# Prefetch of the mixing-weight rows in the last FFN phase: per-buffer load semaphores and an unrolled SP load/store loop

A Trainium2 kernel in raw Bass, reviewed for correctness before it was run.

## The reference

~~~python
import numpy as np
import jax
import jax.numpy as jnp
def _softmax(x, axis=-1):
    return jax.nn.softmax(x, axis=axis)
def _gelu(x):
    return jax.nn.gelu(x, approximate=True)
def _silu(x):
    return jax.nn.silu(x)
def _sigmoid(x):
    return jax.nn.sigmoid(x)
def _layernorm(x, axis=-1, eps=1e-05):
    m = jnp.mean(x, axis=axis, keepdims=True)
    v = jnp.var(x, axis=axis, keepdims=True)
    return (x - m) / jnp.sqrt(v + eps)
def _scatter_add(tgt, idx, src, axis=0):
    return tgt.at[idx].add(src)
def _segment_sum(src, seg, n):
    return jax.ops.segment_sum(src, seg, n)
kernel_name = 'mk_sandwich_d2_jaxref_r8_3f8e07'
def setup_inputs(seed: int=0):
    np.random.seed(seed)
    _w = jnp.asarray
    def _L0_attn_setup():
        import jax, jax.numpy as jnp
        import numpy as np
        D_MODEL = 128
        NUM_HEADS = 16
        HEAD_DIM = D_MODEL // NUM_HEADS
        SCALE = HEAD_DIM ** (-0.5)
        key = jax.random.key(seed)
        k1, k2, k3, k4 = jax.random.split(key, 4)
        B, N = (4, 256)
        x = jax.random.normal(k1, (B, N, D_MODEL), dtype=jnp.float32)
        w_qkv = jax.random.normal(k2, (3 * D_MODEL, D_MODEL), dtype=jnp.float32) * D_MODEL ** (-0.5)
        w_proj = jax.random.normal(k3, (D_MODEL, D_MODEL), dtype=jnp.float32) * D_MODEL ** (-0.5)
        b_proj = jax.random.normal(k4, (D_MODEL,), dtype=jnp.float32) * 0.02
        return {'x': x, 'w_qkv': w_qkv, 'w_proj': w_proj, 'b_proj': b_proj}
    _L0_attn_in = _L0_attn_setup()
    def _L0_ffn_setup():
        import jax, jax.numpy as jnp
        import numpy as np
        B, S, H, E = (2, 1024, 128, 8)
        SCALE = 0.5
        key = jax.random.key(seed)
        k1, k2 = jax.random.split(key)
        x = jax.random.normal(k1, (B, S, H), dtype=jnp.float32)
        gate_w = jax.random.normal(k2, (E, H), dtype=jnp.float32) * 0.02
        coeff = SCALE * (1.0 + 0.05 * jnp.arange(E, dtype=jnp.float32))
        expert_w = coeff[:, None, None] * jnp.eye(H, dtype=jnp.float32)
        return {'x': x, 'gate_w': gate_w, 'expert_w': expert_w}
    _L0_ffn_in = _L0_ffn_setup()
    def _L1_attn_setup():
        import jax, jax.numpy as jnp
        import numpy as np
        B, S, IN_DIM, D_MODEL, NUM_HEADS = (4, 256, 128, 128, 16)
        HEAD_DIM = D_MODEL // NUM_HEADS
        CAUSAL = True
        NEG = -9000000000000000.0
        def _xavier(key, shape):
            fan_out, fan_in = shape
            limit = (6.0 / (fan_in + fan_out)) ** 0.5
            return jax.random.uniform(key, shape, jnp.float32, -limit, limit)
        key = jax.random.key(seed)
        ks = jax.random.split(key, 5)
        x = jax.random.normal(ks[0], (B, S, IN_DIM), jnp.float32)
        Wq = _xavier(ks[1], (D_MODEL, IN_DIM))
        Wk = _xavier(ks[2], (D_MODEL, IN_DIM))
        Wv = _xavier(ks[3], (D_MODEL, IN_DIM))
        Wo = _xavier(ks[4], (D_MODEL, D_MODEL))
        bq = jnp.zeros((D_MODEL,), jnp.float32)
        bk = jnp.zeros((D_MODEL,), jnp.float32)
        bv = jnp.zeros((D_MODEL,), jnp.float32)
        bo = jnp.zeros((D_MODEL,), jnp.float32)
        return {'x': x, 'Wq': Wq, 'bq': bq, 'Wk': Wk, 'bk': bk, 'Wv': Wv, 'bv': bv, 'Wo': Wo, 'bo': bo}
    _L1_attn_in = _L1_attn_setup()
    def _L1_ffn_setup():
        import jax, jax.numpy as jnp
        import numpy as np
        B, S, H = (2, 128, 128)
        E, F = (8, 512)
        GATE_TEMP = 0.1
        key = jax.random.key(seed)
        ks = jax.random.split(key, 6)
        s_h = 1.0 / np.sqrt(H)
        s_f = 1.0 / np.sqrt(F)
        return {'hidden_states': jax.random.normal(ks[0], (B, S, H), dtype=jnp.float32), 'w_router': jax.random.normal(ks[1], (H, E), dtype=jnp.float32) * s_h, 'w_gating': jax.random.normal(ks[2], (H, E), dtype=jnp.float32) * s_h, 'w_gate': jax.random.normal(ks[3], (E, H, F), dtype=jnp.float32) * s_h, 'w_up': jax.random.normal(ks[4], (E, H, F), dtype=jnp.float32) * s_h, 'w_down': jax.random.normal(ks[5], (E, F, H), dtype=jnp.float32) * s_f}
    _L1_ffn_in = _L1_ffn_setup()
    _d = {'L0_attn_x': _L0_attn_in['x'], 'L0_attn_w_qkv': _L0_attn_in['w_qkv'], 'L0_attn_w_proj': _L0_attn_in['w_proj'], 'L0_attn_b_proj': _L0_attn_in['b_proj'], 'L0_ffn_gate_w': _L0_ffn_in['gate_w'], 'L0_ffn_expert_w': _L0_ffn_in['expert_w'], 'L1_attn_Wq': _L1_attn_in['Wq'], 'L1_attn_bq': _L1_attn_in['bq'], 'L1_attn_Wk': _L1_attn_in['Wk'], 'L1_attn_bk': _L1_attn_in['bk'], 'L1_attn_Wv': _L1_attn_in['Wv'], 'L1_attn_bv': _L1_attn_in['bv'], 'L1_attn_Wo': _L1_attn_in['Wo'], 'L1_attn_bo': _L1_attn_in['bo'], 'L1_ffn_w_router': _L1_ffn_in['w_router'], 'L1_ffn_w_gating': _L1_ffn_in['w_gating'], 'L1_ffn_w_gate': _L1_ffn_in['w_gate'], 'L1_ffn_w_up': _L1_ffn_in['w_up'], 'L1_ffn_w_down': _L1_ffn_in['w_down']}
    _x0 = _d['L0_attn_x']
    _d['L0_attn_x'] = jax.random.normal(jax.random.fold_in(jax.random.key(seed), 1), (1, 2048, 128), dtype=_x0.dtype)
    del _x0
    return _d
def reference(L0_attn_x, L0_attn_w_qkv, L0_attn_w_proj, L0_attn_b_proj, L0_ffn_gate_w, L0_ffn_expert_w, L1_attn_Wq, L1_attn_bq, L1_attn_Wk, L1_attn_bk, L1_attn_Wv, L1_attn_bv, L1_attn_Wo, L1_attn_bo, L1_ffn_w_router, L1_ffn_w_gating, L1_ffn_w_gate, L1_ffn_w_up, L1_ffn_w_down):
    def _L0_attn_ref(x, w_qkv, w_proj, b_proj):
        import jax, jax.numpy as jnp
        import numpy as np
        D_MODEL = 128
        NUM_HEADS = 16
        HEAD_DIM = D_MODEL // NUM_HEADS
        SCALE = HEAD_DIM ** (-0.5)
        B, N, C = x.shape
        qkv = jnp.einsum('bnc,dc->bnd', x, w_qkv)
        qkv = qkv.reshape(B, N, 3, NUM_HEADS, HEAD_DIM)
        qkv = jnp.transpose(qkv, (2, 0, 3, 1, 4))
        q, k, v = (qkv[0], qkv[1], qkv[2])
        q = q * SCALE
        attn = jnp.einsum('bhnd,bhmd->bhnm', q, k)
        attn = jax.nn.softmax(attn, axis=-1)
        out = jnp.einsum('bhnm,bhmd->bhnd', attn, v)
        out = jnp.transpose(out, (0, 2, 1, 3)).reshape(B, N, C)
        return jnp.einsum('bnc,dc->bnd', out, w_proj) + b_proj
    def _L0_ffn_ref(x, gate_w, expert_w):
        import jax, jax.numpy as jnp
        import numpy as np
        B, S, H, E = (2, 1024, 128, 8)
        SCALE = 0.5
        scores = jnp.einsum('bsh,eh->bse', x, gate_w)
        chosen = jnp.argmax(scores, axis=-1)
        onehot = jax.nn.one_hot(chosen, gate_w.shape[0], dtype=x.dtype)
        expert_out = jnp.einsum('bsh,efh->bsef', x, expert_w)
        return x + jnp.einsum('bsef,bse->bsf', expert_out, onehot)
    def _L1_attn_ref(x, Wq, bq, Wk, bk, Wv, bv, Wo, bo):
        import jax, jax.numpy as jnp
        import numpy as np
        B, S, IN_DIM, D_MODEL, NUM_HEADS = (4, 256, 128, 128, 16)
        HEAD_DIM = D_MODEL // NUM_HEADS
        CAUSAL = True
        NEG = -9000000000000000.0
        def _xavier(key, shape):
            fan_out, fan_in = shape
            limit = (6.0 / (fan_in + fan_out)) ** 0.5
            return jax.random.uniform(key, shape, jnp.float32, -limit, limit)
        batch, seq, _ = x.shape
        q = x @ Wq.T + bq
        k = x @ Wk.T + bk
        v = x @ Wv.T + bv
        def split(t):
            return t.reshape(batch, seq, NUM_HEADS, HEAD_DIM).transpose(0, 2, 1, 3)
        q, k, v = (split(q), split(k), split(v))
        scores = jnp.einsum('bhqd,bhkd->bhqk', q, k) / jnp.sqrt(jnp.float32(HEAD_DIM))
        if CAUSAL:
            mask = jnp.tril(jnp.ones((seq, seq), bool))
            scores = jnp.where(mask, scores, jnp.float32(NEG))
        attn = jax.nn.softmax(scores, axis=-1)
        out = jnp.einsum('bhqk,bhkd->bhqd', attn, v)
        out = out.transpose(0, 2, 1, 3).reshape(batch, seq, D_MODEL)
        return out @ Wo.T + bo
    def _L1_ffn_ref(hidden_states, w_router, w_gating, w_gate, w_up, w_down):
        import jax, jax.numpy as jnp
        import numpy as np
        B, S, H = (2, 128, 128)
        E, F = (8, 512)
        GATE_TEMP = 0.1
        x = hidden_states
        router_probs = jax.nn.softmax(jnp.einsum('bsh,he->bse', x, w_router), axis=-1)
        gate_weights = jax.nn.softmax(jnp.einsum('bsh,he->bse', x, w_gating) / GATE_TEMP, axis=-1)
        g = jnp.einsum('bsh,ehf->ebsf', x, w_gate)
        u = jnp.einsum('bsh,ehf->ebsf', x, w_up)
        h = jax.nn.silu(g) * u
        expert_out = jnp.einsum('ebsf,efh->ebsh', h, w_down)
        cw = router_probs * gate_weights
        cw = cw / (jnp.sum(cw, axis=-1, keepdims=True) + 1e-09)
        out = jnp.einsum('ebsh,bse->bsh', expert_out, cw)
        return out
    x = L0_attn_x
    x = x + _layernorm(_L0_attn_ref(_layernorm(x, axis=-1), L0_attn_w_qkv, L0_attn_w_proj, L0_attn_b_proj), axis=-1)
    x = x + _layernorm(_L0_ffn_ref(_layernorm(x, axis=-1), L0_ffn_gate_w, L0_ffn_expert_w), axis=-1)
    x = x + _layernorm(_L1_attn_ref(_layernorm(x, axis=-1), L1_attn_Wq, L1_attn_bq, L1_attn_Wk, L1_attn_bk, L1_attn_Wv, L1_attn_bv, L1_attn_Wo, L1_attn_bo), axis=-1)
    x = x + _layernorm(_L1_ffn_ref(_layernorm(x, axis=-1), L1_ffn_w_router, L1_ffn_w_gating, L1_ffn_w_gate, L1_ffn_w_up, L1_ffn_w_down), axis=-1)
    return x
_drawn_inputs = setup_inputs
def setup_inputs(seed=0):
    import zlib
    import numpy as np
    out = dict(_drawn_inputs(seed))
    spreads = {'L1_attn_bq': (0.0, 0.1),
     'L1_attn_bk': (0.0, 0.1),
     'L1_attn_bv': (0.0, 0.1),
     'L1_attn_bo': (0.0, 0.1)}
    factors = {}
    for name, (base, spread) in spreads.items():
        noise = np.random.default_rng([zlib.crc32(name.encode()), seed]).standard_normal(out[name].shape)
        drawn = base * np.exp(spread * noise) if base else spread * noise
        out[name] = jnp.asarray(drawn.astype(out[name].dtype))
    for name, factor in factors.items():
        out[name] = (out[name] * factor).astype(out[name].dtype)
    return out
~~~

## The kernel before

This version passed the check below.

Parts that the change does not touch are left out, as marked.

~~~python
import concourse.bass as bass
from concourse import mybir
from contextlib import ExitStack
FP32 = mybir.dt.float32
BF16 = mybir.dt.bfloat16
ALU = mybir.AluOpType
ACT = mybir.ActivationFunctionType
AX = mybir.AxisListType
P = 128
N = 2048
NT = N // P
C = 512
NC = N // C
TC = C // P
H = 16
HD = P // H
SCALE = HD ** -0.5
NE = 8
F = 512
FB = F // P
LN_EPS = 1e-5
MASKED = -9e15
GATE_TEMP = 0.1
PARTS = 3
ROWS = PARTS * PARTS * HD
NAT_ROWS = 96
SHIFT_ROW = 96
T_ROWS = SHIFT_ROW + PARTS
# ... lines 29 to 38 left out
def sandwich(nc, x_in, w_qkv, w_proj, b_proj, gate_w, expert_w, Wq, bq, Wk, bk, Wv, bv, Wo, bo,
             w_router, w_gating, w_gate, w_up, w_down, out):
    ctx = ExitStack()
    with ctx:
        def sb(name, shape, dt=FP32):
            return ctx.enter_context(nc.sbuf_tensor(name, shape, dt))
        sems = {}
        def sem(name):
            if name not in sems:
                sems[name] = ctx.enter_context(nc.semaphore(name))
            return sems[name]
        X = sb("X", [P, NT, P])
        XN = sb("XN", [P, NT, P])
        XT = sb("XT", [P, N])
        ON = sb("ON", [P, NT, P])
# ... lines 54 to 57 left out
        WT = sb("WT", [P, 16, P])
# ... lines 59 to 91 left out
        A = sb("A", [P, 20480])
        V = A[:, 0:2048].rearrange("p (t h d) -> p t h d", t=NT, h=H)
        VH = [A[:, 2048 + 512 * s:2560 + 512 * s].rearrange("p (t d) -> p t d", t=NT)
              for s in range(2)]
        QS = [A[:, 8192 + 1024 * s:8192 + 1024 * (s + 1)].bitcast(BF16) for s in range(2)]
        KS = [A[:, 10240 + 1024 * s:10240 + 1024 * (s + 1)].bitcast(BF16) for s in range(2)]
        QP = A[:, 12288:15360].bitcast(BF16).rearrange("p (a n) -> p a n", a=PARTS)
        KP = A[:, 15360:18432].bitcast(BF16).rearrange("p (a n) -> p a n", a=PARTS)
        QF = [A[:, 18432 + C * i:18432 + C * (i + 1)] for i in range(2)]
        QR = [A[:, 19456 + C * i:19456 + C * (i + 1)] for i in range(2)]
# ... lines 102 to 104 left out
        CWB = [A[:, 4096 * i:4096 * (i + 1)].rearrange("p (e n) -> p e n", e=NE) for i in range(2)]
        HB = [A[:, 8192 + C * i:8192 + C * (i + 1)] for i in range(4)]
        SG = [A[:, 10240 + C * i:10240 + C * (i + 1)] for i in range(4)]
        XC = [A[:, 12288 + C * i:12288 + C * (i + 1)] for i in range(2)]
        Wd = A[:, 16384:20480].rearrange("p (k h) -> p k h", h=P)
        W_Q, W_K, W_V, W_O = (0, 4), (1, 5), (2, 6), (3, 7)
        W_E = 8
        PS = ctx.enter_context(nc.psum_tensor("PS", [P, 8 * C], FP32))
        def bank(i, n=1):
            return PS[:, i * C:(i + n) * C]
        QD = [nc.dram_tensor(f"q_parts{l}", (PARTS, P, N), BF16, kind="Internal").ap() for l in range(2)]
        KD = [nc.dram_tensor(f"k_parts{l}", (PARTS, P, N), BF16, kind="Internal").ap() for l in range(2)]
        CD = nc.dram_tensor("cw_rows", (NE, N), FP32, kind="Internal").ap()
# ... lines 118 to 125 left out
        def hold_wait():
            nc.vector.tensor_copy(held[:, 1:2], held[:, 0:1])
        def dve_norm(dve, src, ready=None):
            hold_wait()
            for t in range(TC):
# ... lines 131 to 136 left out
            var_chain.n += 1
            nc.vector.tensor_scalar(var_eps[:, :], mv[:, :, 1], LN_EPS, None, ALU.add).then_inc(var_chain.sem, 1)
            std_chain.n += 1
            dve.wait_ge(std_chain.sem, std_chain.value())
            dve_link(dve, nc.vector.reciprocal(rstd[:, :], std[:, :]))
        def dve_scale(dst, src, t):
            return nc.vector.tensor_scalar(dst, src, mv[:, t, 0:1], rstd[:, t:t + 1],
                                           ALU.subtract, ALU.mult)
# ... lines 145 to 150 left out
        def tile_of(buf, c, t):
            return buf[:, c * TC + t, :]
        def chunk_of(buf, c):
            return buf[:, bass.ds(c * TC, TC), :]
        def cols(c, t=0, n=C):
# ... lines 156 to 172 left out
        ORDER = [[0, 1, 2, 3], [0, 3, 1, 2]]
        LEAD = 2
        def max_items(l, c):
            items = []
            for t in range(TC):
                n = N if l == 0 else (TC * c + t + 1) * P
                for s, k0 in enumerate(range(0, n, 2 * C)):
                    pieces = []
# ... lines 181 to 185 left out
        SLOTS = [[2, 2, 2, 2], [1, 1, 2, 2]]
        STEPS = [sum(key_tiles(l, c) for c in range(NC)) for l in range(2)]
        ITEMS = [sum(len(max_items(l, c)) for c in range(NC)) for l in range(2)]
        def units(l, pair_first, pair_last):
# ... lines 190 to 193 left out
            for j in range(2 * NC):
                c = order[j % NC]
                v = j + LEAD
                ahead = None if pair_last and v >= 2 * NC else (v // NC, order[v % NC], item0[v])
                res.append((j, j // NC, c, step, ahead))
                step += key_tiles(l, c)
# ... lines 200 to 203 left out
        def m_pos(l, c):
            return 8 if key_tiles(l, c) > 8 else key_tiles(l, c)
        class Turn:
            def __init__(self, l, g):
# ... lines 208 to 216 left out
        def pairs(eng, l, body):
            body(Turn(l, 0), True, False)
            with eng.Fori(1, H // 2 - 1) as g:
                body(Turn(l, g), False, False)
            body(Turn(l, H // 2 - 1), False, True)
        def asem(l, name):
            return sem(f"{name}{l}")
        def pe_max_item(pe, l, T, s, c, r, item):
# ... lines 225 to 229 left out
            for n, (k, w, diag) in enumerate(pieces):
                dst = PS[:, (at + n) * C:(at + n) * C + w]
                ins = nc.tensor.matmul(dst, q, KS[s % 2][0:NAT_ROWS, k:k + w], start=True, stop=not diag)
                if diag:
                    ins = nc.tensor.matmul(dst[:, w - P:w], identb[:, :], mask_nat[:, :], start=False, stop=True)
            ins.then_inc(asem(l, "max_scores"), 1)
        def pe_max_transpose(pe, l, T, v):
            pe.wait_ge(asem(l, "max_parts_ready"), T.units(v + 1))
            dst = PS[0:PARTS * TC, (6 + v % 2) * C:(6 + v % 2) * C + P // 2].bitcast(BF16)
            nc.tensor.transpose(dst, max_parts[:, v % 2, :, :].rearrange("p a t -> p (a t)"),
                                identb[:, :]).then_inc(asem(l, "max_rows"), 1)
        def pe_attention(pe, l):
# ... lines 242 to 251 left out
            def body(T, first, last):
                for j, s, c, step0, ahead in units(l, first, last):
                    nk = key_tiles(l, c)
                    items = max_items(l, ahead[1]) if ahead else []
                    opos, _ = o_pos(l, c, len(items))
                    mpos = m_pos(l, c)
# ... lines 258 to 261 left out
                    def scores(i):
# ... lines 263 to 265 left out
                        if i == 0:
                            pe.wait_ge(asem(l, "max_shift"), T.units(j + 1) * 48)
                        q0 = P * (i - (nk - TC)) if l == 1 and i >= nk - TC else 0
                        dst = PS[:, (4 + n % 2) * C + q0:(5 + n % 2) * C]
                        diag = l == 1 and i >= nk - TC
                        ins = nc.tensor.matmul(dst, KS[s][0:T_ROWS, i * P:(i + 1) * P],
                                               QS[s][0:T_ROWS, c * C + q0:(c + 1) * C], start=True, stop=not diag)
                        if diag:
                            ins = nc.tensor.matmul(dst[:, 0:P], identb[:, :], mask_t[:, :], start=False, stop=True)
                        ins.then_inc(asem(l, "scores_t"), 1)
                    def weigh(i):
# ... lines 277 to 280 left out
                        diag = l == 1 and i >= nk - TC
                        q0 = P * (i % TC) if diag and c > 0 else 0
                        src = probs_diag[:, i % TC, q0:C] if diag else probs[:, n % 4, :]
                        g = i % TC
                        nc.tensor.matmul(PS[32 * g:32 * g + 32, ob + q0:ob + C], VH[s][:, i, :], src,
                                         start=i < TC, stop=i >= nk - TC,
                                         skip_group_check=True).then_inc(asem(l, "weighed"), 1)
# ... lines 288 to 291 left out
                    for i in range(nk + 2):
                        if i == opos and has_o:
                            pe.wait_ge(asem(l, "o_copied"), T.units(j))
                            for t in range(TC):
                                ins = nc.tensor.transpose(
                                    PS[:, (6 + (j + 1) % 2) * C + t * P:(6 + (j + 1) % 2) * C + (t + 1) * P],
                                    o_sb[:, (j + 1) % 2, t * P:(t + 1) * P], ident[:, :])
# ... lines 299 to 312 left out
            for t in range(TC):
                ins = nc.tensor.transpose(PS[:, 7 * C + t * P:7 * C + (t + 1) * P],
                                          o_sb[:, 1, t * P:(t + 1) * P], ident[:, :])
            ins.then_inc(asem(l, "o_transposed"), 1)
        def act_o_copy(act, l, T, j):
            n = sum(key_tiles(l, ORDER[l][u % NC]) for u in range(j + 1)) if j >= 0 else 0
            act.wait_ge(asem(l, "weighed"), T.steps(n))
            if not (isinstance(T.g, int) and T.g == 0 and j < 2):
                act.wait_ge(asem(l, "o_used"), T.units(j - 1))
            nc.scalar.copy(o_sb[:, j % 2, :], bank(6 + j % 2)).then_inc(asem(l, "o_copied"), 1)
        def act_max_copy(act, l, T, v):
            act.wait_ge(asem(l, "max_rows"), T.units(v + 1))
            if not (isinstance(T.g, int) and T.g == 0 and v < 2):
                act.wait_ge(asem(l, "max_shift"), T.units(v - 1) * 48)
            src = PS[0:PARTS * TC, (6 + v % 2) * C:(6 + v % 2) * C + P // 2].bitcast(BF16)
            nc.scalar.copy(max_row[0:PARTS * TC, v % 2, :], src).then_inc(asem(l, "max_row_copied"), 1)
        def act_attention(act, l):
            act_max_copy(act, l, Turn(l, 0), 0)
            def body(T, first, last):
                for j, s, c, step0, ahead in units(l, first, last):
                    nk = key_tiles(l, c)
                    for i in range(nk):
# ... lines 335 to 344 left out
                        elif not (first and n < 4):
                            act.wait_ge(asem(l, "weighed"), T.steps(n - 3))
                        q0 = P * (i % TC) if diag else 0
                        dst = probs_diag[:, i % TC, q0:C] if diag else probs[:, n % 4, :]
                        nc.scalar.activation(dst, PS[:, (4 + n % 2) * C + q0:(5 + n % 2) * C], ACT.Exp,
                                             scale=SCALE).then_inc(asem(l, "exp_done"), 1)
# ... lines 351 to 366 left out
        MAX_LINKS = 4
# ... lines 368 to 374 left out
        def dve_output(dve, l, T, j, s, c):
            dve.wait_ge(asem(l, "o_transposed"), T.units(j + 1))
            if not (isinstance(T.g, int) and T.g == 0 and j == 0):
                dve.wait_ge(asem(l, "o_used"), T.units(j))
            src = bank(6 + j % 2).rearrange("p (t g d) -> p t d g", t=TC, g=4)
            dve_link(dve, nc.vector.tensor_reduce(osum[:, :, :], src[:, :, 0:HD + 1, :], AX.X, ALU.add))
            dve_link(dve, nc.vector.reciprocal(oinv[:, :], osum[:, :, HD]))
            dst = ON[:, c * TC:(c + 1) * TC, bass.ds(T.heads(s) * HD, HD)]
            nc.vector.tensor_tensor(dst, osum[:, :, 0:HD], oinv[:, :].unsqueeze(2).broadcast_to((P, TC, HD)),
                                    ALU.mult).then_inc(asem(l, "o_used"), 1)
        OUT_LINKS = 2
        def dve_attention(dve, l):
# ... lines 387 to 394 left out
            def body(T, first, last):
                for j, s, c, step0, ahead in units(l, first, last):
                    items = max_items(l, ahead[1]) if ahead else []
                    _, before = o_pos(l, c, len(items))
                    pj = j - 1
                    for n in range(len(items) + 1):
                        if n == before and not (first and j == 0):
                            dve_output(dve, l, T, pj, pj // NC if pj >= 0 else -1, ORDER[l][pj % NC])
                        if n < len(items):
                            dve_reduce(dve, l, T, j + LEAD, ahead[2] + n, items[n])
# ... lines 405 to 409 left out
            turns = H // 2 - 2
            with dve.Fori(1, H // 2 - 1) as g:
                base = link_chain.n
                link_chain.n -= per
# ... lines 414 to 429 left out
        OPERANDS = 2 * PARTS * 16
        def sp_operands(sp, l, head, s):
            for a in range(PARTS):
                rows = slice(a * PARTS * HD, (a + 1) * PARTS * HD)
                q = bass.AP(QD[l].tensor, head * (HD * N) + a * P * N, [[0, PARTS], [N, HD], [1, N]])
                k = bass.AP(KD[l].tensor, head * (HD * N), [[P * N, PARTS], [N, HD], [1, N]])
                sp.dma_start(QS[s][rows, :], q).then_inc(asem(l, "operands"), 16)
                sp.dma_start(KS[s][rows, :], k).then_inc(asem(l, "operands"), 16)
# ... lines 438 to 456 left out
        def dve_front(dve, l):
            with loop(dve, [link_chain, var_chain, std_chain], [3, 1, 1]) as c:
                dve_norm(dve, lambda t: tile_of(X, c, t))
                for t in range(TC):
                    ins = dve_scale(tile_of(XN, c, t), tile_of(X, c, t), t)
                ins.then_inc(sem(f"xn_ready{l}"), 1)
            with loop(dve, [link_chain], [6]) as c:
                for i, parts in ((0, QP), (1, KP)):
                    dve.wait_ge(sem(f"qk_biased{l}"), c * 2 + (i + 1))
# ... lines 466 to 470 left out
                dve.wait_ge(sem(f"v_ready{l}"), c + 1)
                dst = V[:, bass.ds(c * TC, TC), :, 0:HD]
                src = bank(3).rearrange("p (t h d) -> p t h d", t=TC, h=H)
                if l == 0:
                    ins = nc.vector.tensor_copy(dst, src)
                else:
                    b = bias_bc[:, 1, :].rearrange("p (h d) -> p h d", h=H).unsqueeze(1).broadcast_to((P, TC, H, HD))
                    ins = nc.vector.tensor_tensor(dst, src, b, ALU.add)
                ins.then_inc(sem(f"v_taken{l}"), 1)
        def pe_transposes(src, b):
            for t in range(TC):
                ins = nc.tensor.transpose(PS[:, b * C + t * P:b * C + (t + 1) * P], src(t), ident[:, :])
            return ins
        def pe_front(pe, l):
            for c in range(NC):
# ... lines 486 to 489 left out
                for i, w in ((0, W_Q[l]), (1, W_K[l])):
                    pe.wait_ge(sem(f"qk_biased{l}"), c * 2)
                    nc.tensor.matmul(bank(1 + i), WT[:, w, :], XT[:, cols(c)], start=True, stop=True)\
                        .then_inc(sem(f"qk_ready{l}"), 1)
                pe.wait_ge(sem(f"v_taken{l}"), c)
                for t in range(TC):
                    ins = nc.tensor.matmul(PS[:, 3 * C + t * P:3 * C + (t + 1) * P], XT[:, cols(c, t, P)],
                                           WT[:, W_V[l], :], start=True, stop=True)
                ins.then_inc(sem(f"v_ready{l}"), 1)
        def act_front(act, l):
            with loop(act, act_norms, [1, 1]) as c:
                act_std(act)
            with act.Fori(0, NC) as c:
                act.wait_ge(sem(f"x_transposed{l}"), c + 1)
                nc.scalar.copy(XT[:, cols(c)], bank(0)).then_inc(sem(f"xt_ready{l}"), 1)
                for i in range(2):
                    act.wait_ge(sem(f"qk_ready{l}"), c * 2 + (i + 1))
                    act.wait_ge(sem(f"parts_ready{l}"), c * 2)
                    if l == 0:
                        ins = nc.scalar.copy(QF[i], bank(1 + i))
                    else:
                        ins = nc.scalar.activation(QF[i], bank(1 + i), ACT.Identity, bias=bias_qk[:, i:i + 1])
                    ins.then_inc(sem(f"qk_biased{l}"), 1)
        def sp_front(sp, l):
            with sp.Fori(0, NC) as c:
                for i, (parts, dst) in enumerate(((QP, QD[l]), (KP, KD[l]))):
                    sp.wait_ge(sem(f"parts_ready{l}"), c * 2 + (i + 1))
                    sp.dma_start(dst[:, :, cols(c)].rearrange("a p n -> p a n"), parts[:, :, cols(c)])\
                        .then_inc(sem(f"parts_stored{l}"), 16)
        def pe_project(pe, l):
            pe.wait_ge(asem(l, "o_used"), H * NC)
            for c in range(NC):
# ... lines 522 to 525 left out
                for t in range(TC):
                    ins = nc.tensor.matmul(PS[:, C + t * P:C + (t + 1) * P], XT[:, cols(c, t, P)],
                                           WT[:, W_O[l], :], start=True, stop=True)
                ins.then_inc(sem(f"y_ready{l}"), 1)
        def act_project(act, l):
            with loop(act, act_norms, [1, 1]) as c:
                act.wait_ge(sem(f"ot_transposed{l}"), c + 1)
                nc.scalar.copy(XT[:, cols(c)], bank(0)).then_inc(sem(f"ot_ready{l}"), 1)
                act_std(act)
        def dve_project(dve, l):
            bias = bias_bc[:, 0 if l == 0 else 2, :].unsqueeze(1).broadcast_to((P, TC, P))
            with loop(dve, [link_chain, var_chain, std_chain], [5, 1, 1]) as c:
                dve.wait_ge(sem(f"y_ready{l}"), c + 1)
                ins = nc.vector.tensor_tensor(chunk_of(XN, c), bank(1).rearrange("p (t n) -> p t n", t=TC), bias,
                                              ALU.add)
                ins.then_inc(sem(f"y_taken{l}"), 1)
# ... lines 542 to 544 left out
        def dve_residual(dve, c):
            for t in range(TC):
                ins = dve_scale(tile_of(XN, c, t), tile_of(XN, c, t), t)
            dve_link(dve, ins)
            dve_link(dve, nc.vector.tensor_tensor(chunk_of(X, c), chunk_of(X, c), chunk_of(XN, c), ALU.add))
        def dve_pick(dve):
            with loop(dve, [link_chain, var_chain, std_chain], [3, 1, 1]) as c:
                dve_norm(dve, lambda t: tile_of(X, c, t))
                for t in range(TC):
                    ins = dve_scale(tile_of(XN, c, t), tile_of(X, c, t), t)
                ins.then_inc(sem("pick_xn"), 1)
            with loop(dve, [link_chain, var_chain, std_chain], [4 + 2 * TC + 5, 1, 1]) as c:
                dve.wait_ge(sem("pick_scores"), c + 1)
                s = bank(1)[:, 0:TC * NE].rearrange("p (t e) -> p t e", t=TC)
# ... lines 559 to 579 left out
        def pe_pick(pe):
            for c in range(NC):
# ... lines 582 to 586 left out
                for t in range(TC):
                    ins = nc.tensor.matmul(PS[:, C + t * NE:C + (t + 1) * NE], XT[:, cols(c, t, P)], gateT[:, :],
                                           start=True, stop=True)
                ins.then_inc(sem("pick_scores"), 1)
                for t in range(TC):
                    if t >= 2:
                        pe.wait_ge(sem("pick_taken"), c * TC + (t - 1))
                    else:
                        pe.wait_ge(sem("pick_taken"), c * TC)
                    for i in range(2):
                        w = WT[:, W_E + 4 * i:W_E + 4 * (i + 1), :].rearrange("p e f -> p (e f)")
                        ins = nc.tensor.matmul(bank(2 + 2 * (t % 2) + i), XT[:, cols(c, t, P)], w, start=True, stop=True)
                    ins.then_inc(sem("pick_experts"), 1)
        def act_pick(act):
            with loop(act, act_norms, [1, 1]) as c:
                act_std(act)
            with loop(act, act_norms, [1, 1]) as c:
                act.wait_ge(sem("pick_transposed"), c + 1)
                nc.scalar.copy(XT[:, cols(c)], bank(0)).then_inc(sem("pick_xt"), 1)
                act_std(act)
        def dve_mix(dve):
            with loop(dve, [link_chain, var_chain, std_chain], [3, 1, 1]) as c:
                dve_norm(dve, lambda t: tile_of(X, c, t))
                for t in range(TC):
                    ins = dve_scale(tile_of(XN, c, t), tile_of(X, c, t), t)
                ins.then_inc(sem("mix_xn"), 1)
            dve.wait_ge(sem("mix_logits"), NC)
            def bc(v):
                return v.unsqueeze(3).broadcast_to((P, NT, 2, NE))
            lg = bank(1)[:, 0:NT * 2 * NE].rearrange("p (t k e) -> p t k e", t=NT, k=2)
            dve_link(dve, nc.vector.tensor_reduce(lred[:, :, :], lg, AX.X, ALU.max))
            nc.vector.tensor_tensor(logit[:, :, :, :], lg, bc(lred[:, :, :]), ALU.subtract).then_inc(sem("mix_shifted"), 1)
            dve.wait_ge(sem("mix_exp"), 2)
            dve_link(dve, nc.vector.tensor_reduce(lred[:, :, :], expo[:, :, :, :], AX.X, ALU.add))
            dve_link(dve, nc.vector.reciprocal(linv[:, :, :], lred[:, :, :]))
            dve_link(dve, nc.vector.tensor_tensor(logit[:, :, :, :], expo[:, :, :, :], bc(linv[:, :, :]), ALU.mult))
            dve_link(dve, nc.vector.tensor_tensor(cw[:, :, :], logit[:, :, 0, :], logit[:, :, 1, :], ALU.mult))
            dve_link(dve, nc.vector.tensor_reduce(lred[:, :, 0], cw[:, :, :], AX.X, ALU.add))
            dve_link(dve, nc.vector.tensor_scalar(linv[:, :, 0], lred[:, :, 0], 1e-9, None, ALU.add))
            dve_link(dve, nc.vector.reciprocal(lred[:, :, 1], linv[:, :, 0]))
            nc.vector.tensor_tensor(cw[:, :, :], cw[:, :, :], lred[:, :, 1].unsqueeze(2).broadcast_to((P, NT, NE)),
                                    ALU.mult).then_inc(sem("mix_cw"), 1)
            with dve.Fori(0, NC // 2) as cc:
                link_chain.enter(cc, 8)
                var_chain.enter(cc, 2)
                std_chain.enter(cc, 2)
                for k in range(2):
                    dve_mix_chunk(dve, cc * 2 + k, k)
            for ch in (link_chain, var_chain, std_chain):
                ch.leave(NC // 2)
        def dve_mix_chunk(dve, c, k):
            def weighted(e):
                if e == 0:
                    dve.wait_ge(sem("cw_loaded"), c * 16 + 16)
                if e >= 2:
                    dve.wait_ge(sem("mix_u"), c * 32 + 4 * (e - 1))
                else:
                    dve.wait_ge(sem("mix_u"), c * 32)
                nc.vector.tensor_tensor(XC[e % 2], XT[:, cols(c)], CWB[k][:, e, :], ALU.mult).then_inc(sem("mix_xc"), 1)
            weighted(0)
            for i in range(32):
                if i % FB == 0 and i // FB + 1 < NE:
                    weighted(i // FB + 1)
                dve.wait_ge(sem("mix_silu"), c * 32 + (i + 1))
                dve.wait_ge(sem("mix_u"), c * 32 + (i + 1))
                if i >= 4:
                    dve.wait_ge(sem("mix_down"), c * 32 + (i - 3))
                nc.vector.tensor_tensor(HB[i % 4], SG[i % 4], bank(4 + i % 2), ALU.mult).then_inc(sem("mix_h"), 1)
            dve.wait_ge(sem("mix_back"), c + 1)
            nc.vector.tensor_copy(chunk_of(XN, c), bank(0).rearrange("p (t n) -> p t n", t=TC)).then_inc(sem("mix_got"), 1)
            dve.wait_ge(sem("mix_got"), c + 1)
            dve_norm(dve, lambda t: tile_of(XN, c, t))
            for t in range(TC):
                ins = dve_scale(tile_of(XN, c, t), tile_of(XN, c, t), t)
            dve_link(dve, ins)
            nc.vector.tensor_tensor(chunk_of(X, c), chunk_of(X, c), chunk_of(XN, c), ALU.add).then_inc(sem("x_final"), 1)
        def act_mix(act):
            with loop(act, act_norms, [1, 1]) as c:
                act_std(act)
            with act.Fori(0, NC) as c:
                act.wait_ge(sem("mix_transposed"), c + 1)
                nc.scalar.copy(XT[:, cols(c)], bank(0)).then_inc(sem("mix_xt"), 1)
            act.wait_ge(sem("mix_shifted"), 1)
            nc.scalar.activation(expo[:, :, 0, :], logit[:, :, 0, :], ACT.Exp).then_inc(sem("mix_exp"), 1)
            nc.scalar.activation(expo[:, :, 1, :], logit[:, :, 1, :], ACT.Exp, scale=1.0 / GATE_TEMP)\
                .then_inc(sem("mix_exp"), 1)
            act.wait_ge(sem("cw_transposed"), 1)
            nc.scalar.copy(cwT[:, :], bank(0)[:, 0:P]).then_inc(sem("cw_rows"), 1)
            with loop(act, act_norms, [1, 1]) as c:
                for i in range(32):
                    act.wait_ge(sem("mix_g"), c * 32 + (i + 1))
                    if i >= 4:
                        act.wait_ge(sem("mix_h"), c * 32 + (i - 3))
                    nc.scalar.activation(SG[i % 4], bank(2 + i % 2), ACT.Silu).then_inc(sem("mix_silu"), 1)
                act.wait_ge(sem("mix_down"), c * 32 + 32)
                nc.scalar.copy(o_sb[:, 0, :], bank(6)).then_inc(sem("mix_out"), 1)
                act_std(act)
        def pe_mix(pe):
            for c in range(NC):
                pe.wait_ge(sem("mix_xn"), c + 1)
                pe.wait_ge(sem("mix_xt"), c)
                pe_transposes(lambda t: tile_of(XN, c, t), 0).then_inc(sem("mix_transposed"), 1)
                pe.wait_ge(sem("mix_xt"), c + 1)
                for t in range(TC):
                    ins = nc.tensor.matmul(PS[:, bass.ds(c * (TC * 2 * NE) + (C + t * 2 * NE), 2 * NE)],
                                           XT[:, cols(c, t, P)], rgw[:, :, :].rearrange("p k e -> p (k e)"),
                                           start=True, stop=True)
                ins.then_inc(sem("mix_logits"), 1)
            pe.wait_ge(sem("mix_cw"), 1)
            nc.tensor.transpose(bank(0)[:, 0:P], cw[:, :, :].rearrange("p t e -> p (t e)"), ident[:, :])\
                .then_inc(sem("cw_transposed"), 1)
            with pe.Fori(0, NC) as c:
                def down(i):
                    pe.wait_ge(sem("mix_h"), c * 32 + (i + 1))
                    if i == 0:
                        pe.wait_ge(sem("mix_out"), c)
                        pe.wait_ge(sem("wd_loaded"), 16)
                    nc.tensor.matmul(bank(6), Wd[:, i, :], HB[i % 4], start=i == 0, stop=i == 31)\
                        .then_inc(sem("mix_down"), 1)
                for i in range(32):
                    e, f = divmod(i, FB)
                    pe.wait_ge(sem("mix_silu"), c * 32 + (i - 1 if i >= 2 else 0))
                    nc.tensor.matmul(bank(2 + i % 2), Wg[:, e, f * P:(f + 1) * P], XT[:, cols(c)], start=True, stop=True)\
                        .then_inc(sem("mix_g"), 1)
                    pe.wait_ge(sem("mix_h"), c * 32 + (i - 1 if i >= 2 else 0))
                    if f == 0:
                        pe.wait_ge(sem("mix_xc"), c * NE + (e + 1))
                    nc.tensor.matmul(bank(4 + i % 2), Wu[:, e, f * P:(f + 1) * P], XC[e % 2], start=True, stop=True)\
                        .then_inc(sem("mix_u"), 1)
                    if i >= 1:
                        down(i - 1)
                down(31)
                pe.wait_ge(sem("mix_out"), c + 1)
                pe.wait_ge(sem("cw_rows"), 1)
                pe.wait_ge(sem("mix_got"), c)
                pe_transposes(lambda t: o_sb[:, 0, t * P:(t + 1) * P], 0).then_inc(sem("mix_back"), 1)
        def sp_mix(sp):
            sp.wait_ge(sem("x_transposed1"), NC)
            sp.wait_ge(asem(1, "o_used"), H * NC)
            sp.dma_start(Wd[:, :, :], w_down.rearrange("e (f p) h -> p (e f) h", p=P)).then_inc(sem("wd_loaded"), 16)
            sp.wait_ge(sem("cw_rows"), 1)
            for t in range(NT):
                sp.dma_start(CD[:, t * P:(t + 1) * P], cwT[t * NE:(t + 1) * NE, :]).then_inc(sem("cw_stored"), 16)
            sp.wait_ge(sem("cw_stored"), NT * 16)
            with sp.Fori(0, NC // 2) as cc:
                for k in range(2):
                    c = cc * 2 + k
                    sp.wait_ge(sem("mix_xc"), cc * (2 * NE) + (k - 1) * NE if k else cc * (2 * NE))
                    src = bass.AP(CD.tensor, c * C, [[0, P], [N, NE], [1, C]])
                    sp.dma_start(CWB[k], src).then_inc(sem("cw_loaded"), 16)
                    sp.wait_ge(sem("cw_loaded"), c * 16 + 16)
                    if k == 0:
                        with_store = None
                for k in range(2):
                    c = cc * 2 + k
                    sp.wait_ge(sem("x_final"), c + 1)
                    sp.dma_start(out[0].rearrange("(t p) d -> p t d", p=P)[:, bass.ds(c * TC, TC), :], chunk_of(X, c))\
                        .then_inc(sem("stored"), 16)
            sp.wait_ge(sem("stored"), NC * 16)
        CONSTS, PADS = 4 + NE, 5
        block = ctx.enter_context(nc.Block())
        @block.sync
        def _(sp):
            sp.dma_start(X[:, :, :], x_in[0].rearrange("(t p) d -> p t d", p=P)).then_inc(sem("x_loaded"), 16)
            sp.dma_start(raw[:, 0:3, :], w_qkv.rearrange("(b p) c -> p b c", p=P)).then_inc(sem("w_loaded"), 16)
            for i, w in ((3, w_proj), (4, Wq), (5, Wk), (6, Wv), (7, Wo)):
                sp.dma_start(raw[:, i, :], w).then_inc(sem("w_loaded"), 16)
            sp.dma_start(raw[:, W_E:W_E + NE, :], expert_w.rearrange("e f h -> f e h")).then_inc(sem("w_loaded"), 16)
            sp.dma_start(raw_gate, gate_w).then_inc(sem("w_loaded"), 16)
            for i, b in enumerate((b_proj, bv, bo)):
                sp.dma_start(bias_bc[:, i, :], b.partition_broadcast(P)).then_inc(sem("b_loaded"), 16)
            for i, b in enumerate((bq, bk)):
                sp.dma_start(bias_qk[:, i:i + 1], b.rearrange("(p a) -> p a", a=1)).then_inc(sem("b_loaded"), 16)
            for i, w in enumerate((w_router, w_gating)):
                sp.dma_start(rgw[:, i, :], w).then_inc(sem("b_loaded"), 16)
            sp.dma_start(Wg[:, :, :], w_gate.rearrange("e h f -> h e f")).then_inc(sem("wgu_loaded"), 16)
            sp.dma_start(Wu[:, :, :], w_up.rearrange("e h f -> h e f")).then_inc(sem("wgu_loaded"), 16)
            sp_front(sp, 0)
            sp_attention(sp, 0)
            sp_front(sp, 1)
            sp_attention(sp, 1)
            sp_mix(sp)
        @block.gpsimd
        def _(pool):
            nc.gpsimd.memset(ident[:, :], 0.0).then_inc(sem("zeroed"), 1)
            nc.gpsimd.memset(identb[:, :], 0.0).then_inc(sem("zeroed"), 1)
            nc.gpsimd.memset(mask_nat[:, :], 0.0).then_inc(sem("zeroed"), 1)
            nc.gpsimd.memset(mask_t[:, :], 0.0).then_inc(sem("zeroed"), 1)
            pool.wait_ge(sem("zeroed"), 4)
            for m in (ident, identb):
                nc.gpsimd.affine_select(out=m[:, :], in_=m[:, :], compare_op=ALU.not_equal, fill=1.0, base=0,
                                        pattern=[[-1, P]], channel_multiplier=1).then_inc(sem("consts"), 1)
            nc.gpsimd.affine_select(out=mask_nat[:, :], in_=mask_nat[:, :], compare_op=ALU.is_ge, fill=MASKED, base=0,
                                    pattern=[[-1, P]], channel_multiplier=1).then_inc(sem("consts"), 1)
            nc.gpsimd.affine_select(out=mask_t[:, :], in_=mask_t[:, :], compare_op=ALU.is_ge, fill=MASKED, base=0,
                                    pattern=[[1, P]], channel_multiplier=-1).then_inc(sem("consts"), 1)
            for e in range(NE):
                nc.gpsimd.memset(tie[:, :, e], float(NE - e)).then_inc(sem("consts"), 1)
            for s in range(2):
                nc.gpsimd.memset(VH[s], 0.0).then_inc(sem("v_zeroed"), 1)
                pool.wait_ge(sem("v_zeroed"), s + 1)
                nc.gpsimd.memset(VH[s][:, :, HD], 1.0).then_inc(sem("pads"), 1)
                nc.gpsimd.memset(QS[s], 0.0).then_inc(sem("pads"), 1)
# ... lines 790 to 816 left out
        def _(dve):
# ... lines 818 to 830 left out
            dve_mix(dve)
        @block.tensor
        def _(pe):
            pe.wait_ge(sem("consts"), CONSTS)
            pe.wait_ge(sem("w_loaded"), 8 * 16)
            for b in range(4):
                for i in range(4):
                    ins = nc.tensor.transpose(PS[:, (b + 1) * C + i * P:(b + 1) * C + (i + 1) * P], raw[:, 4 * b + i, :],
                                              ident[:, :])
                ins.then_inc(sem("w_transposed"), 1)
            nc.tensor.transpose(bank(5)[:, 0:NE], raw_gate, ident[0:NE, 0:NE]).then_inc(sem("w_transposed"), 1)
            pe.wait_ge(sem("w_ready"), 5)
            pe.wait_ge(sem("b_loaded"), 7 * 16)
# ... lines 844 to 853 left out
INS = ['L0_attn_x', 'L0_attn_w_qkv', 'L0_attn_w_proj', 'L0_attn_b_proj', 'L0_ffn_gate_w', 'L0_ffn_expert_w',
       'L1_attn_Wq', 'L1_attn_bq', 'L1_attn_Wk', 'L1_attn_bk', 'L1_attn_Wv', 'L1_attn_bv', 'L1_attn_Wo', 'L1_attn_bo',
       'L1_ffn_w_router', 'L1_ffn_w_gating', 'L1_ffn_w_gate', 'L1_ffn_w_up', 'L1_ffn_w_down']
def kernel(**inputs):
    import numpy as np
    import concourse.bacc as bacc
    from concourse.bass_utils import run_bass_kernel_spmd
    nc = bacc.Bacc("TRN2", target_bir_lowering=False, num_devices=1)
    arrays, args = {}, []
    for name in INS:
        a = np.ascontiguousarray(inputs[name])
        arrays[f"in_{name}"] = a
        args.append(nc.dram_tensor(f"in_{name}", a.shape, mybir.dt.from_np(a.dtype), kind="ExternalInput").ap())
    out = nc.dram_tensor("out", (1, N, P), FP32, kind="ExternalOutput").ap()
# ... lines 868 to 871 left out
~~~

## The change

The broadcast mixing weights for each 512-token chunk are loaded into two buffers, `CWB[0]` and `CWB[1]`. The change puts the first two loads in flight together: chunks 0 and 1 are requested at once, and each later chunk is requested after its buffer is free, ahead of the store of a finished chunk. Each buffer gets its own completion semaphore, so SP no longer waits for one load before it issues the next. The SP loop becomes a plain Python loop over the four chunks, and the Vector engine waits on the semaphore of the buffer it is about to read.

~~~diff
--- before.py
+++ after.py
@@ -630,15 +630,16 @@
                 link_chain.enter(cc, 8)
                 var_chain.enter(cc, 2)
                 std_chain.enter(cc, 2)
                 for k in range(2):
-                    dve_mix_chunk(dve, cc * 2 + k, k)
+                    dve_mix_chunk(dve, cc, k)
             for ch in (link_chain, var_chain, std_chain):
                 ch.leave(NC // 2)
-        def dve_mix_chunk(dve, c, k):
+        def dve_mix_chunk(dve, cc, k):
+            c = cc * 2 + k
             def weighted(e):
                 if e == 0:
-                    dve.wait_ge(sem("cw_loaded"), c * 16 + 16)
+                    dve.wait_ge(sem(f"cw_loaded{k}"), cc * 16 + 16)
                 if e >= 2:
                     dve.wait_ge(sem("mix_u"), c * 32 + 4 * (e - 1))
                 else:
                     dve.wait_ge(sem("mix_u"), c * 32)
@@ -727,22 +728,21 @@
             sp.wait_ge(sem("cw_rows"), 1)
             for t in range(NT):
                 sp.dma_start(CD[:, t * P:(t + 1) * P], cwT[t * NE:(t + 1) * NE, :]).then_inc(sem("cw_stored"), 16)
             sp.wait_ge(sem("cw_stored"), NT * 16)
-            with sp.Fori(0, NC // 2) as cc:
-                for k in range(2):
-                    c = cc * 2 + k
-                    sp.wait_ge(sem("mix_xc"), cc * (2 * NE) + (k - 1) * NE if k else cc * (2 * NE))
-                    src = bass.AP(CD.tensor, c * C, [[0, P], [N, NE], [1, C]])
-                    sp.dma_start(CWB[k], src).then_inc(sem("cw_loaded"), 16)
-                    sp.wait_ge(sem("cw_loaded"), c * 16 + 16)
-                    if k == 0:
-                        with_store = None
-                for k in range(2):
-                    c = cc * 2 + k
-                    sp.wait_ge(sem("x_final"), c + 1)
-                    sp.dma_start(out[0].rearrange("(t p) d -> p t d", p=P)[:, bass.ds(c * TC, TC), :], chunk_of(X, c))\
-                        .then_inc(sem("stored"), 16)
+            out_v = out[0].rearrange("(t p) d -> p t d", p=P)
+            def load(c):
+                if c >= 2:
+                    sp.wait_ge(sem("mix_xc"), 1 + (c - 1) * NE)
+                src = bass.AP(CD.tensor, c * C, [[0, P], [N, NE], [1, C]])
+                sp.dma_start(CWB[c % 2], src).then_inc(sem(f"cw_loaded{c % 2}"), 16)
+            load(0)
+            load(1)
+            for c in range(NC):
+                if c + 2 < NC:
+                    load(c + 2)
+                sp.wait_ge(sem("x_final"), c + 1)
+                sp.dma_start(out_v[:, c * TC:(c + 1) * TC, :], chunk_of(X, c)).then_inc(sem("stored"), 16)
             sp.wait_ge(sem("stored"), NC * 16)
         CONSTS, PADS = 4 + NE, 5
         block = ctx.enter_context(nc.Block())
         @block.sync
~~~

## The check

The check is the build for the chip, then a run in the instruction-level simulator with its race detector on. The run must end, and the outputs must be finite and agree with the reference within bounds. The ways it can end:

A. it passes
B. a data race: two accesses to the same memory (SBUF, PSUM or DRAM) that nothing orders, a PSUM bank conflict among them
C. a semaphore race: a wait that different increments can meet, or an increment or clear that is not ordered with a wait and can change what the wait sees
D. deadlock or hang: instructions wait on each other for ever, whether the build finds the cycle, the simulator stops, or the run times out
E. NaN or inf turns up in an output or on the way
F. wrong values: finite, but they differ from the reference by more than the check allows
G. a read of memory that was never written or still holds another tile's data, or an access out of bounds
H. the build refuses the kernel: no space, an operand or instruction that the hardware rules do not allow, or a check of the builder such as low-precision accumulation
I. the chip stops the program with an error

## The review, before the run

**Reuse of `CWB` (highest risk).** SP writes `CWB[c % 2]` by DMA. Only `weighted(e)` on the Vector engine reads it, as `CWB[k][:, e, :]`, and each of those reads increments `mix_xc`. There are eight per chunk, so the last read of chunk c-2 brings the count to (c-1)*8.
- `load(2)` waits for 1+8 = 9. All 8 reads of chunk 0 are done, plus the first read of chunk 1, which is in the other buffer.
- `load(3)` waits for 1+16 = 17. All reads of chunk 1 are done (16), plus one of chunk 2.

The wait is one stronger than the reuse needs, never weaker. `mix_xc` has one incrementing engine, which is in order, so each value names one instruction.

**Can the stronger wait deadlock?** Count 9 needs `weighted(0)` of chunk 1. That needs `cw_loaded1 >= 16`, and `load(1)` is issued before the loop. It also needs `mix_u >= 32`, which is PE work on chunk 0. Count 17 needs `weighted(0)` of chunk 2, hence `cw_loaded0 >= 32`. `load(2)`, issued in trip 0, supplies this before trip 1 asks for 17.

SP stalls on these waits before the store of chunk c. No engine waits on `stored` except SP at the end, so the delayed store holds nobody up. `x_final` reaches c+1 before chunk c+1 begins, so it is already met when SP arrives at it. Trips 2 and 3 contain no load.

**`cw_loaded0` and `cw_loaded1`.** With `c = cc * 2 + k`, c % 2 equals k, so loader and reader name the same semaphore. The wait `cc * 16 + 16` gives 16 and 32, against loads 0 and 2 on one semaphore and 1 and 3 on the other.

The Trainium skill page on DMA warns that two DMAs in flight on one semaphore can meet a wait early. Here `load(2)` follows `mix_xc >= 9`, so the Vector engine has passed its wait for 16 on `cw_loaded0` and load 0 has landed. `load(3)` follows 17, after chunk 1's wait on `cw_loaded1`. The same chain orders the two writes of each buffer, so dropping SP's own wait on `cw_loaded` loses no ordering.

**First loads against earlier contents.** `CWB` lies over A[0:8192], where `V` and `VH` lived. `sp.wait_ge(asem(1, "o_used"), H * NC)` and `cw_rows` still precede both loads. The old first trip waited for `mix_xc` of 0 for both k, so `load(1)` had no protection from earlier phases that it has now lost.

**Neighbours in A.** `HB`, `SG`, `XC` and `Wd` start at 8192, 10240, 12288 and 16384. None overlaps `CWB`.

**DRAM `CD`.** All sixteen row stores are awaited by `cw_stored` at NT*16 before any load. Nothing writes `CD` later, so two concurrent reads are safe.

**Output stores.** Each waits for `x_final >= c + 1`, which the last add into that X chunk increments. Output regions are disjoint. Four DMAs may share `stored`, but the only wait is for the full total of 64.

**Shapes and builder.** `out_v[:, c*TC:(c+1)*TC, :]` is [128, 4, 128], the same as `chunk_of(X, c)`. `bass.ds` with Python integers already occurs in the PE logits loop of `pe_mix`. The load's source pattern is unchanged apart from an integer offset. One extra semaphore is small against the visible set.

**Numerics.** The arithmetic is untouched; `c` is rebuilt inside `dve_mix_chunk`, so the other waits and slices have the same values.

The place that deserves least trust is `1 + (c - 1) * NE`, because it makes SP wait on a chunk whose own load must already have been issued. The numbers above close it.

Chances: A 94%, B 1.5%, C 1.5%, D 1%, E 0.3%, F 0.5%, G 0.4%, H 0.6%, I 0.2%.

Forecast: A

## The result

The version passed the check.

## Which parts matter

Each of these was run through the same check:

- the change without its part at lines 634 to 640 (from `dve_mix_chunk(dve, cc * 2 + k, k)`) of the kernel before: deadlocked ("DeadlockException: Deadlock detected! / simulate(): machine quiescent with 18 timeline(s) still parked — deadlock: /   core 0 I-12569: parked on DeviceAcquire { device: Engine { engine: PE, component: WAIT_STAGE }, role: OTHER, parts: DeviceParts { mask: 65535, mode: 0 } }")
- the change without its part at lines 731 to 744 (from `with sp.Fori(0, NC // 2) as cc:`) of the kernel before: deadlocked ("DeadlockException: Deadlock detected! / simulate(): machine quiescent with 18 timeline(s) still parked — deadlock: /   core 0 I-12616: parked on DeviceAcquire { device: Engine { engine: PE, component: WAIT_STAGE }, role: OTHER, parts: DeviceParts { mask: 65535, mode: 0 } }")

## Why

The pass rests on three things: which semaphore each load raises, when a buffer may be overwritten, and whether the new waits can always be met.

**Two loads in flight.** SP issues `load(0)` and `load(1)` back to back with no wait between them. They raise different semaphores through `sem(f"cw_loaded{c % 2}")`, and the Vector engine waits on `sem(f"cw_loaded{k}")`. Since `c = cc * 2 + k`, the two names agree. Each semaphore sees two loads of 16, against waits `cc * 16 + 16` of 16 and 32.

With one shared semaphore, the wait for 16 could be met by a mix of increments from both loads. The Trainium skill's page on DMA bandwidth and descriptors describes that effect for two DMAs sharing a semaphore. That form was not run.

**Overwriting a buffer.** Each `weighted(e)` reads `CWB[k]` and raises `mix_xc`, eight times per chunk. `load(2)` waits for 1 + 8 = 9, so all eight reads of chunk 0 are done. `load(3)` waits for 17, past the 16 reads of chunks 0 and 1. A threshold one chunk lower, 1 for `load(2)`, would let the DMA write `CWB[0]` while chunk 0 still reads it; not run. By the count, 8 and 16 would already be enough, so the extra 1 is margin; 8 for `load(2)` was not run either.

**One load per semaphore at a time.** At `mix_xc` 9 the Vector engine has passed its wait for 16 on `cw_loaded0`, so load 0 has landed before load 2 starts. At 17 the same holds for `cw_loaded1`. This replaces the removed SP wait on `cw_loaded`.

**No cycle.** On SP, `load(1)` stands before the loop. On the Vector engine, the ninth `mix_xc` comes from `weighted(0)` of chunk 1, whose own waits are `cw_loaded1` at 16 and `mix_u` at 32; chunk 0, which the Vector engine finishes first, needs no SP step later than `load(0)`. The seventeenth comes from chunk 2, whose load SP issued in the trip before it asks for 17.

Two slips would close a cycle, neither of them run. A threshold of 17 for `load(2)` would make SP wait for a read of chunk 2, which itself waits for that load. Keeping `c * 16 + 16` on the split semaphores would make chunk 1 wait for 32, which `cw_loaded1` reaches only with `load(3)`, and that load needs chunk 2 to have begun.

**The two halves belong together.** The runs with a part left out show this.
- Without the Vector part, the Vector engine's first `weighted(0)` waits on `cw_loaded`, and SP raises only `cw_loaded0` and `cw_loaded1`. `mix_xc` then stays 0, so SP stops at its wait for 9 and PE at its wait on `mix_xc`.
- Without the SP part, the Vector engine waits for 16 on `cw_loaded0`, which nothing raises. SP issues its first two loads, passes its own waits on `cw_loaded`, and stops at `x_final`, which the Vector engine raises only at the end of a chunk.

Both runs deadlocked. The printed message names a parked PE instruction but no semaphore, so the chains come from the code. `sem(name)` creates any name on first use, so a mismatched name is not refused there.

**Stores.** Moving `load(c + 2)` ahead of a store delays only the store. No other shown wait uses `stored` than SP's last, for the full 64.

The two runs settle that both sides must change together. They do not test the thresholds.

## On a chip

A simulator pass does not show how much time the earlier loads save, or whether they save any; nothing shown measures it. For correctness on a chip, the Trainium skill's DMA page says that only the full count of 16 means the data has landed, and by the code each wait on `cw_loaded0` or `cw_loaded1` takes the full count from one load in flight per semaphore.

## The review in hindsight

The forecast was right. The deciding step was working out `1 + (c - 1) * NE` as 9 and 17, and then asking both questions of it: whether the buffer's last read is inside the count, and whether the read that supplies the extra 1 can happen without the load being held back. "`load(1)` is issued before the loop" and "`load(2)`, issued in trip 0, supplies this before trip 1 asks for 17" close the cycle by code order.

The check that each semaphore holds at most one load in flight was equally necessary, because the removed SP wait used to give that.

The review confirmed that loader and reader "name the same semaphore", but did not say what a mismatch would do. The runs with a part left out show that case as a deadlock.

## What to carry to other kernels

When loads that were waited for one by one become overlapping, give each buffer in flight its own semaphore and recount the waits per buffer, because the old count over all chunks no longer fits. When a semaphore is renamed or split, check the raising and the waiting side together; each half alone deadlocked here. For every reuse wait, count that the last read of the buffer is included, and that the instruction which supplies the count does not need the load being held back.
